# A change to a kernel

A Trainium2 kernel in raw Bass. Each change is traced through the code before it is run; then its result is given, and at the end why.

## The inputs

The reference program's inputs, by name, type and shape:

~~~text
x: float32 [128, 128, 128]
adj: float32 [128, 128, 128]
L0_gnn_epsilon: float32 []
L0_gnn_W1: float32 [128, 512]
L0_gnn_b1: float32 [512]
L0_gnn_rms_weight: float32 [512]
L0_gnn_W2: float32 [512, 128]
L0_gnn_b2: float32 [128]
L0_ffn_W_gat: float32 [128, 16]
L0_ffn_att_src: float32 [4, 4]
L0_ffn_att_dst: float32 [4, 4]
L0_ffn_b_gat: float32 [16]
L0_ffn_ln_gamma: float32 [16]
L0_ffn_ln_beta: float32 [16]
L0_ffn_W1: float32 [4, 128, 256]
L0_ffn_b1: float32 [4, 256]
L0_ffn_W2: float32 [4, 256, 128]
L0_ffn_b2: float32 [4, 128]
L0_ffn_edge_index: int32 [2, 524288]
L1_gnn_W: float32 [128, 128]
L1_gnn_a: float32 [256, 1]
L1_ffn_gate_w: float32 [128, 8]
L1_ffn_gate_b: float32 [8]
L1_ffn_W1: float32 [8, 128, 256]
L1_ffn_b1: float32 [8, 256]
L1_ffn_W2: float32 [8, 256, 128]
L1_ffn_b2: float32 [8, 128]
~~~

## The kernel

This version passes the check below. Parts that the changes do not touch are left out, as marked.

~~~python
from contextlib import ExitStack
import concourse.bass as bass
from concourse import mybir
F32 = mybir.dt.float32
U32 = mybir.dt.uint32
I32 = mybir.dt.int32
U16 = mybir.dt.uint16
BF16 = mybir.dt.bfloat16
ALU = mybir.AluOpType
ACT = mybir.ActivationFunctionType
AX = mybir.AxisListType
P = 128
# ... lines 13 to 19 left out
HC = HEADS * CH
ROW = HC + HEADS
TAB = HC + 2 * HEADS
GC = 9
GROUP = GC * P
RING = 4
PARTS = 3
class Scope:
# ... lines 28 to 33 left out
    def sb(self, name, shape, dt=F32):
        return self.ctx.enter_context(self.nc.sbuf_tensor(f"{self.tag}_{name}", shape, dt))
    def bank(self, name):
        return self.ctx.enter_context(self.nc.psum_tensor(f"{self.tag}_{name}", [P, 512], F32))
    def sem(self, name):
        return self.ctx.enter_context(self.nc.semaphore(f"{self.tag}_{name}"))
    def block(self):
        return self.ctx.enter_context(self.nc.Block())
class Done:
    def __init__(self, eng, sem):
        self.eng, self.sem, self.base, self.n = eng, sem, 0, 0
    def link(self, ins):
        self.n += 1
        ins.then_inc(self.sem, 1)
        self.eng.wait_ge(self.sem, self.base + self.n)
    def mark(self, ins):
        self.n += 1
        ins.then_inc(self.sem, 1)
    def wait(self):
        self.eng.wait_ge(self.sem, self.base + self.n)
# ... lines 54 to 62 left out
class Sorter:
    def __init__(self, v, own, bufs):
        self.me, self.v, self.bufs = Done(v, own), v, bufs
    def exchange(self, pos, lo, n, d, first=False, directed=False):
        v, me = self.v, self.me
        src, dst = self.bufs[pos][:, lo:lo + n], self.bufs[1 - pos][:, lo:lo + n]
        if directed:
            s = src.rearrange("p (a q t d) -> p a q t d", q=2, t=2, d=d)
            o = dst.rearrange("p (a q t d) -> p a q t d", q=2, t=2, d=d)
            for q in range(2):
                plain, negated = s[:, :, q, q, :], s[:, :, q, 1 - q, :]
                me.mark(v.scalar_tensor_tensor(out=o[:, :, q, 0, :], in0=negated, scalar=-1.0, in1=plain,
# ... lines 75 to 77 left out
                if q == 0:
                    me.mark(last)
# ... lines 80 to 82 left out
        if first:
            me.mark(v.scalar_tensor_tensor(out=o[:, :, 0, :], in0=s[:, :, 1, :], scalar=-1.0, in1=s[:, :, 0, :],
# ... lines 85 to 87 left out
        me.mark(v.tensor_tensor(o[:, :, 0, :], s[:, :, 0, :], s[:, :, 1, :], ALU.min))
        return v.tensor_tensor(o[:, :, 1, :], s[:, :, 0, :], s[:, :, 1, :], ALU.max)
def sort_edges(nc, edge_index, sorted_src, sorted_dst, tables, nodes):
# ... lines 91 to 97 left out
    with Scope(nc, "sort") as s:
# ... lines 99 to 108 left out
        ident = s.sb("ident", [P, P])
# ... lines 110 to 132 left out
        banks = [s.bank(f"bank{k}") for k in range(8)]
# ... lines 134 to 138 left out
        turned = s.sem("turned")
# ... lines 140 to 183 left out
        def _(pool):
            pool.memset(no_src[:, :], 0).then_inc(consts, 1)
            pool.memset(no_dst[:, :], 2 * CLASS).then_inc(consts, 1)
            pool.memset(ident[:, :], 0.0).then_inc(consts, 1)
            pool.memset(ones[:, :], 1.0).then_inc(consts, 1)
            pool.memset(sum_to_last[:, :], 0.0).then_inc(consts, 1)
            pool.iota(iota_p[:, :], [[0, 1]], base=0, channel_multiplier=1,
                      allow_small_or_imprecise_dtypes=True).then_inc(consts, 1)
            pool.iota(odd[:, :], [[0, 1]], base=0, channel_multiplier=1).then_inc(consts, 1)
            pool.iota(block_no[:, :], [[0, P]], base=0, channel_multiplier=1,
                      allow_small_or_imprecise_dtypes=True).then_inc(consts, 1)
            pool.iota(bound_row[:, :], [[P, 2 * blocks]], base=0, channel_multiplier=0,
                      allow_small_or_imprecise_dtypes=True).then_inc(consts, 1)
            pool.iota(bound_col[:, :], [[CLASS, 2]], base=0, channel_multiplier=P,
                      allow_small_or_imprecise_dtypes=True).then_inc(consts, 1)
            pool.iota(iota_g[:, :], [[1, gmax]], base=0, channel_multiplier=0,
                      allow_small_or_imprecise_dtypes=True).then_inc(consts, 1)
            pool.wait_ge(consts, 11)
            pool.affine_select(out=first_to_last[:, :], in_=ident[:, :], compare_op=ALU.not_equal, fill=1.0,
                               base=P - 1, pattern=[[-1, P]], channel_multiplier=1).then_inc(consts, 1)
            pool.affine_select(out=shift_up[:, :], in_=ident[:, :], compare_op=ALU.not_equal, fill=1.0,
                               base=-1, pattern=[[-1, P]], channel_multiplier=1).then_inc(consts, 1)
            pool.affine_select(out=upto[:, :], in_=ones[:, :], compare_op=ALU.is_ge, fill=0.0,
                               base=0, pattern=[[1, P]], channel_multiplier=-1).then_inc(consts, 1)
            pool.memset(sum_to_last[:, P - 1:P], 1.0).then_inc(consts, 1)
            pool.wait_ge(consts, 15)
            pool.affine_select(out=ident[:, :], in_=ident[:, :], compare_op=ALU.not_equal, fill=1.0,
                               base=0, pattern=[[-1, P]], channel_multiplier=1).then_inc(consts, 1)
        @block.tensor
        def _(pe):
            pe.wait_ge(consts, 16)
            for t in range(turns):
                keys = bufs[holds[t]]
                for h in range(2):
                    pe.wait_ge(half_ready, 2 * t + h + 1)
                    for q in range(4):
                        for c in range(4):
                            at = P * (16 * h + 4 * q + c)
                            mm = pe.transpose(banks[4 * h + q][:, P * c:P * c + P], keys[:, at:at + P], ident[:, :])
                        mm.then_inc(pe_turned, 1)
            pe.wait_ge(below_ready, 1)
            pe.matmul(banks[0][:, 0:2 * blocks], ones[:, :], below[:, :], start=True, stop=True)
            for u in range(2):
                mm = pe.matmul(banks[1][:, u:u + 1], below[:, P * u:P * u + P], ones[:, 0:1], start=True, stop=True)
            mm.then_inc(rows_summed, 1)
# ... lines 229 to 254 left out
        def _(act):
            n = 0
            for t in range(turns):
                keys = bufs[1 - holds[t]]
                for h in range(2):
                    for q in range(4):
                        n += 1
                        at = 512 * (4 * h + q)
                        act.wait_ge(pe_turned, n)
                        act.activation(keys[:, at:at + 512], banks[4 * h + q][:, :], ACT.Copy).then_inc(turned, 1)
        @block.vector
        def _(v):
# ... lines 267 to 271 left out
            me.mark(v.tensor_scalar(cls[:, :], src[:, :], float(nodes - 1), float(CLASS), ALU.is_equal, ALU.mult))
            me.mark(v.tensor_scalar(bufs[0][:, :], dst[:, :], float(nodes), float(2 * CLASS), ALU.is_ge, ALU.mult))
            me.mark(v.tensor_single_scalar(odd[:, :], odd[:, :], 1, ALU.bitwise_and))
            me.wait()
            me.mark(v.tensor_scalar(sign[:, 0:1], odd[:, :], -2.0, 1.0, ALU.mult, ALU.add))
            me.mark(v.tensor_scalar(sign[:, 1:2], odd[:, :], 2.0, -1.0, ALU.mult, ALU.add))
# ... lines 278 to 284 left out
            for t in range(2):
                me.mark(v.tensor_scalar(keys[:, :, t], made[:, :, t], sign[:, t:t + 1], None, ALU.mult))
# ... lines 287 to 295 left out
            def stages(pos, h, distances, directed=False, first=False):
                for n, d in enumerate(distances):
                    ins = sorter.exchange(pos, h * half, half, d, first=first and n == 0,
                                          directed=directed and n == 0)
                    pos ^= 1
                    if n < len(distances) - 1:
                        me.link(ins)
                return pos, ins
            for h in range(2):
                after, ins = stages(pos, h, [1 << j for j in reversed(range(row_bits - 1))])
                ins.then_inc(half_ready, 1)
            pos = after
            assert pos == holds[0]
            t = 0
            for k in levels:
                for h in range(2):
                    v.wait_ge(turned, 8 * t + 4 * h + 4)
                    after, ins = stages(1 - holds[t], h, [1 << j for j in reversed(range(k - row_bits))],
                                        directed=k < bits, first=True)
                    me.link(ins)
                pos = after
                me.link(sorter.exchange(pos, 0, cols, half))
                pos ^= 1
                for h in range(2):
                    after, ins = stages(pos, h, [P << j for j in reversed(range(4))])
                    ins.then_inc(half_ready, 1)
                t += 1
                assert after == holds[t]
                for h in range(2):
                    v.wait_ge(turned, 8 * t + 4 * h + 4)
                    after, ins = stages(1 - holds[t], h, [1 << j for j in reversed(range(7))])
                    ins.then_inc(half_ready, 1)
                t += 1
                assert after == holds[t]
            v.wait_ge(half_ready, 2 * turns + 2)
            ints = bufs[1 - final][:, :].bitcast(I32)
            me.mark(v.tensor_single_scalar(ints, bufs[final][:, :].bitcast(I32), LOW_BITS, ALU.logical_shift_right))
# ... lines 333 to 339 left out
            me.mark(v.tensor_scalar(bufs[1 - final][:, :], cls[:, :], float(2 * CLASS), 0.0, ALU.is_lt, ALU.add,
                                    accum_out=valid[:, :]))
            v.wait_ge(rows_summed, 1)
            v.tensor_scalar(row_of[:, :], banks[0][:, 0:2 * blocks], iota_p[:, 0:1], None, ALU.is_equal)\
                .then_inc(row_ready, 1)
            me.mark(v.tensor_copy(before_n[:, :], banks[1][:, 0:2]))
# ... lines 346 to 359 left out
            for u in range(2):
                ins = v.tensor_scalar(begin_diag[:, u, :], ident[:, :], begin[:, u:u + 1], None, ALU.mult)
                if u == 0:
                    me.mark(ins)
            ins.then_inc(diag_ready, 1)
# ... lines 365 to 368 left out
            for u in range(2):
                ins = v.tensor_scalar(offset[:, u, :], spans[:, :], end[:, u:u + 1], 0.0, ALU.is_lt, ALU.add,
                                      accum_out=n_win[:, u:u + 1])
                if u == 0:
                    me.mark(ins)
            ins.then_inc(n_ready, 1)
            v.wait_ge(first_done, 1)
            me.mark(v.memset(tables["first"][:, :, blocks:], n_edges))
            me.mark(v.tensor_copy(tables["first"][:, :, 0:blocks],
                                  banks[3][:, 0:2 * blocks].rearrange("p (u b) -> p u b", u=2)))
            v.wait_ge(n_summed, 1)
            me.mark(v.tensor_copy(upto_n[:, :], banks[1][:, 0:2]))
            me.mark(v.tensor_reduce(end[:, 0:1], banks[2][:, 0:2], AX.X, ALU.max))
            me.wait()
            me.mark(v.tensor_tensor(before_n[:, :], upto_n[:, :], n_win[:, :], ALU.subtract))
            me.mark(v.tensor_scalar(tables["count"][:, :], end[:, 0:1], 1.0, None, ALU.max))
# ... lines 385 to 388 left out
            for u in range(2):
                me.mark(v.tensor_scalar(offset[:, u, :], iota_g[:, :], upto_n[:, u:u + 1], None, ALU.is_lt))
# ... lines 391 to 396 left out
            for u in range(2):
                v.wait_ge(tables_done, u + 1)
                me.mark(v.tensor_scalar(tables["more"][:, u, :], banks[4 + 2 * u][:, 0:gmax], float(n_edges), None,
                                        ALU.add))
                me.mark(v.tensor_copy(tables["block"][:, u, :], banks[5 + 2 * u][:, 0:gmax]))
# ... lines 402 to 407 left out
        me.link(v.scalar_tensor_tensor(out=work, in0=work, scalar=-0.5, in1=x, op0=ALU.mult, op1=ALU.mult))
        me.link(v.scalar_tensor_tensor(out=y, in0=work, scalar=1.5, in1=y, op0=ALU.add, op1=ALU.mult))
def norm_rows(v, me, turn, src, stats, mv, rstd, out):
    v.sem_inc(turn, 1)
    for j in range(TB):
        me.mark(v.bn_stats(stats[:, j, :], src[j]))
    me.wait()
    v.sem_inc(turn, 1)
    for j in range(TB):
        me.mark(v.bn_aggr(mv[:, j, 0:2], stats[:, j, :]))
# ... lines 418 to 420 left out
    for j in range(TB):
        ins = v.tensor_scalar(out[:, j, :], src[j], mv[:, j, 0:1], rstd[:, j:j + 1], ALU.subtract, ALU.mult)
    return ins
def gin_layer(nc, x, adj, w, keep):
    tiles = x.shape[0]
# ... lines 426 to 429 left out
    with Scope(nc, "gin") as s:
        ident = s.sb("ident", [P, P])
# ... lines 432 to 452 left out
        b_h = [s.bank(f"b_h{k}") for k in range(TB)]
        b_ht = [s.bank(f"b_ht{k}") for k in range(2)]
        b_adj = b_agg = b_xt = s.bank("b_turn")
        b_o = b_p = s.bank("b_o")
# ... lines 457 to 485 left out
        def _(sp):
# ... lines 487 to 491 left out
            def load(t0, k):
                sp.dma_start(adj_sb[:, k, :, :], av[:, bass.ds(t0, TB), :]).then_inc(arrived[k], 16)
                sp.dma_start(x_keep[:, bass.ds(t0, TB), :], xv[:, bass.ds(t0, TB), :]).then_inc(arrived[k], 16)
            for k in range(2):
                load(k * TB, k)
            with sp.Fori(0, groups // 2 - 1) as i:
# ... lines 498 to 501 left out
        def _(pool):
            pool.memset(ident[:, :], 0.0).then_inc(consts, 1)
            pool.wait_ge(consts, 1)
            pool.affine_select(out=ident[:, :], in_=ident[:, :], compare_op=ALU.not_equal, fill=1.0,
                               base=0, pattern=[[-1, P]], channel_multiplier=1).then_inc(consts, 1)
        @block.tensor
        def _(pe):
            pe.wait_ge(weights, 16 * 7)
            pe.wait_ge(consts, 2)
            with pe.Fori(0, groups // 2) as i:
                for k in range(2):
                    g = 2 * i + k
                    pe.wait_ge(arrived[k], 32 * i + 32)
                    for j in range(TB):
                        mm = pe.transpose(b_adj[:, P * j:P * j + P], adj_sb[:, k, j, :], ident[:, :])
                    mm.then_inc(adj_turned, 1)
                    pe.wait_ge(adj_ready, g + 1)
                    pe.wait_ge(xn_ready, g + 1)
                    for j in range(TB):
                        mm = pe.matmul(b_agg[:, P * j:P * j + P], xn[:, j, :], adj_t[:, j, :],
                                       start=True, stop=True)
                    mm.then_inc(agg_done, 1)
# ... lines 524 to 526 left out
                    def turn_hidden(j):
# ... lines 528 to 530 left out
                        for c in range(HK):
                            mm = pe.transpose(b_ht[j % 2][:, P * c:P * c + P], hb[:, j, P * c:P * c + P],
                                              ident[:, :])
                        mm.then_inc(h_turned, 1)
                    turn_hidden(0)
                    for j in range(TB):
# ... lines 537 to 539 left out
                        for c in range(HK):
                            mm = pe.matmul(b_o[:, P * j:P * j + P], ht[:, j % 2, P * c:P * c + P], w2[:, c, :],
                                           start=(c == 0), stop=(c == HK - 1))
                        mm.then_inc(out_done, 1)
                    pe.wait_ge(norm_ready, g + 1)
                    for j in range(TB):
                        mm = pe.transpose(b_xt[:, P * j:P * j + P], xn[:, j, :], ident[:, :])
                    mm.then_inc(x_turned, 1)
                    pe.wait_ge(xt_kept, g + 1)
                    for j in range(TB):
                        mm = pe.matmul(b_p[:, HC * j:HC * j + HC], xt[:, j, :], wg[:, :], start=True, stop=True)
                    mm.then_inc(proj_done, 1)
        @block.scalar
        def _(act):
            act.wait_ge(weights, 16 * 7)
            with act.Fori(0, groups) as g:
                act.wait_ge(agg_done, g + 1)
                act.activation(flat(agg_t[:, :, :]), b_agg[:, :], ACT.Copy).then_inc(agg_ready, 1)
# ... lines 558 to 565 left out
                act.activation(flat(xt[:, :, :]), b_xt[:, :], ACT.Copy).then_inc(xt_ready, 1)
                act.activation(flat(xt_keep[:, bass.ds(g * TB, TB), :]), b_xt[:, :], ACT.Copy).then_inc(xt_kept, 1)
        @block.vector
        def _(v):
# ... lines 570 to 573 left out
            with v.Fori(0, groups // 2) as i:
                for k in range(2):
                    g = 2 * i + k
                    me.base, me.n = per * g, 0
                    src = x_keep[:, bass.ds(g * TB, TB), :]
# ... lines 579 to 581 left out
                    v.scalar_tensor_tensor(
                        out=adj_t[:, :, :], in0=over(ident[:, :].unsqueeze(1), [P, TB, P]),
# ... lines 584 to 605 left out
                    v.tensor_copy(proj_keep[:, bass.ds(g * TB, TB), 0:HC],
                                  b_p[:, 0:TB * HC].rearrange("p (a b) -> p a b", a=TB)).then_inc(proj_kept, 1)
                    n = me.n
            assert n == per, n
def edge_attention(nc, w, sorted_src, sorted_dst, tables, table, keep):
    tiles = keep["x"].shape[1]
# ... lines 612 to 616 left out
    E = CH
    LOOK = PARTS * HEADS
    SUM = PARTS * ROW
    with Scope(nc, "att") as s:
        ident = s.sb("ident", [P, P])
        iota_b = s.sb("iota_b", [P, P], BF16)
        node_no = s.sb("node_no", [P, 2, tiles + RING])
        base_no = s.sb("base_no", [P, tiles + RING])
# ... lines 625 to 628 left out
        beta = s.sb("beta", [P, HC])
        self_e = s.sb("self_e", [P, tiles, HEADS])
        hub_e = s.sb("hub_e", [P, tiles, HEADS])
        far = s.sb("far", [P, tiles, HEADS])
        rest = hub_e
        far_parts = s.sb("far_parts", [P, tiles + 1, PARTS, HEADS], BF16)
        hub_row = s.sb("hub_row", [P, TAB])
        hub = s.sb("hub", [P, tiles + RING])
        more_hub = s.sb("more_hub", [P, tiles])
        work = s.sb("work", [P, tiles, 2])
        small = s.sb("small", [P, tiles])
        small2 = s.sb("small2", [P, tiles])
        rs = s.sb("rs", [P, tiles])
        top = s.sb("top", [P, HEADS])
        top_sb = s.sb("top_sb", [P, HEADS])
        idx = s.sb("idx", [P, RING, GC], I32)
# ... lines 645 to 650 stand in the diff
        got = s.sb("got", [P, RING, GC, TAB])
        oh = s.sb("oh", [P, 2, GC, P], BF16)
        oht = s.sb("oht", [P, 2, GC, P], BF16)
        look = s.sb("look", [P, GC, HEADS])
        msg = s.sb("msg", [P, GC, ROW])
        left = s.sb("left", [P, GC, ROW])
        parts = s.sb("parts", [P, 2, GC, PARTS, ROW], BF16)
        added = s.sb("added", [P, ROW])
        more_count = s.sb("more_count", [P, 1])
        space = [a[:, :, :, :].rearrange("p k c n -> p (k c n)").bitcast(F32) for a in (oh, oht)]
        scores, *pick = [a.rearrange("p (t f) -> p t f", f=E) for a in
# ... lines 662 to 669 stand in the diff
        top_all = s.sem("top_all")
        shifted = s.sem("shifted")
        exps_done = s.sem("exps_done")
        table_out = s.sem("table_out")
        hub_in = s.sem("hub_in")
        more_in = s.sem("more_in")
# ... lines 676 to 681 stand in the diff
        more_free = s.sem("more_free")
        rows_in = [s.sem(f"rows_in{k}") for k in range(RING)]
        wide_in = [s.sem(f"wide_in{k}") for k in range(2)]
        gathered = [s.sem(f"gathered{k}") for k in range(RING)]
        turn = s.sem("turn")
        turn_s = s.sem("turn_s")
# ... lines 688 to 693 stand in the diff
        sum_done = s.sem("sum_done")
        diff_ready = s.sem("diff_ready")
        diff_exp = s.sem("diff_exp")
        block = s.block()
        rounds = tiles // RING
        def rows_at(array, at):
            return array[bass.ds(at, GROUP), :].rearrange("(p c) o -> p (c o)", p=P)
        def wide_at(at):
            return sorted_dst[bass.ds(at, GROUP), :].rearrange("n o -> o n").broadcast_to([P, GROUP])
        def count_of(eng):
            return eng.value_load(tables["count"][0:1, 0:1], min_val=1, max_val=gmax)
        @block.sync
        def _(sp):
            for dst, src, n in ((att_src, "att_src", HC), (att_dst, "att_dst", HC), (b_gat, "b_gat", HC),
                                (gamma, "ln_gamma", HC), (beta, "ln_beta", HC)):
                sp.dma_start(dst[:, :], rows_of(w[src], n)).then_inc(weights, 16)
            sp.wait_ge(exps_done, 2)
            sp.dma_start(table.rearrange("(t n) f -> n t f", n=P), hk[:, :, :]).then_inc(table_out, 16)
            sp.wait_ge(table_out, 16)
            sp.dma_start(hub_row[:, :], table[nodes - 1:nodes, :].broadcast_to([P, TAB])).then_inc(hub_in, 16)
            n = count_of(sp)
            with sp.Fori(0, n) as g:
                at = [sp.value_load(more[0:1, u, bass.ds(g, 1)], min_val=0, max_val=n_edges) for u in range(2)]
                sp.wait_ge(more_free, g + 1)
# ... lines 718 to 747 stand in the diff
                    sp.sem_inc(turn_s, 1)
                    sp.wait_ge(gathered[k], (16 * GC) * i + 16 * GC)
                    sp.sem_inc(turn_s, 1)
                    rows(later, k)
# ... lines 752 to 758 stand in the diff
            pool.iota(iota_b[:, :], [[1, P]], base=0, channel_multiplier=0,
                      allow_small_or_imprecise_dtypes=True).then_inc(consts, 1)
            pool.iota(node_no[:, :, :], [[CLASS, 2], [P, tiles + RING]], base=0, channel_multiplier=1,
                      allow_small_or_imprecise_dtypes=True).then_inc(consts, 1)
            pool.iota(base_no[:, :], [[P, tiles + RING]], base=0, channel_multiplier=0,
                      allow_small_or_imprecise_dtypes=True).then_inc(consts, 1)
            pool.wait_ge(consts, 4)
            pool.affine_select(out=ident[:, :], in_=ident[:, :], compare_op=ALU.not_equal, fill=1.0,
                               base=0, pattern=[[-1, P]], channel_multiplier=1).then_inc(consts, 1)
            pool.wait_ge(top_ready, 1)
            pool.partition_all_reduce(top_sb[:, :], top[:, :], P, bass.bass_isa.ReduceOp.max).then_inc(top_all, 1)
            pool.wait_ge(table_out, 16)
            def gather(k, done):
                for c in range(GC):
                    pool.indirect_dma_start(
                        out=got[:, k, c, :], out_offset=None, in_=table,
                        in_offset=bass.IndirectOffsetOnAxis(ap=idx[:, k, c:c + 1].bitcast(U32), axis=0))\
                        .then_inc(done, 16)
            n = count_of(pool)
            with pool.Fori(0, n) as g:
                pool.wait_ge(more_in, 32 * g + 32)
                pool.sem_inc(turn, 1)
                gather(0, more_got)
                pool.wait_ge(more_got, (16 * GC) * g + 16 * GC)
                pool.sem_inc(turn, 1)
            pool.wait_ge(more_free, n + 1)
            for k in range(RING - 1):
                pool.wait_ge(rows_in[k], 32)
                pool.sem_inc(turn, 1)
                gather(k, gathered[k])
            with pool.Fori(0, rounds) as i:
                for k in range(RING):
                    m = (k + RING - 1) % RING
                    pool.wait_ge(rows_in[m], 32 * i + (32 if k == 0 else 64))
                    pool.wait_ge(msg_ready, RING * i + k + 1)
                    pool.sem_inc(turn, 1)
                    gather(m, gathered[m])
            for k in range(RING):
                pool.wait_ge(gathered[k], (16 * GC) * rounds + (16 * GC if k < RING - 1 else 0))
                pool.sem_inc(turn, 1)
        @block.tensor
        def _(pe):
            pe.wait_ge(consts, 5)
            def look_up(blk, k, bank, done):
                for c in range(GC):
                    mm = pe.matmul(bank[:, LOOK * c:LOOK * c + LOOK], oht[:, k, c, :],
                                   far_parts[:, bass.ds(blk, 1), :, :].rearrange("p o a h -> p (o a h)"),
                                   start=True, stop=True)
                mm.then_inc(done, 1)
            def scatter(k, bank, done):
                for c in range(GC):
                    mm = pe.matmul(bank[:, 0:SUM], oh[:, k % 2, c, :],
# ... lines 811 to 833 stand in the diff
            act.activation(hk[:, :, HC + HEADS:TAB], hk[:, :, HC:HC + HEADS], ACT.Exp, scale=SLOPE)\
                .then_inc(exps_done, 1)
            act.wait_ge(exps_done, 1)
# ... lines 837 to 842 stand in the diff
        def _(v):
# ... lines 844 to 849 stand in the diff
            me.link(v.tensor_tensor(prod[:, :, :], h, over(att_src[:, :].unsqueeze(1), T3), ALU.mult))
            me.link(v.tensor_reduce(near_e, prod[:, :, :].rearrange("p t (h c) -> p t h c", c=CH), AX.X, ALU.add))
            v.tensor_reduce(top[:, :], near_e.rearrange("p t h -> p h t"), AX.X, ALU.max).then_inc(top_ready, 1)
            me.link(v.tensor_tensor(prod[:, :, :], h, over(att_dst[:, :].unsqueeze(1), T3), ALU.mult))
            me.link(v.tensor_reduce(far[:, :, :], prod[:, :, :].rearrange("p t (h c) -> p t h c", c=CH),
                                    AX.X, ALU.add))
            v.wait_ge(top_all, 1)
            top_b = over(top_sb[:, :].unsqueeze(1), T2)
            v.tensor_tensor(near_e, near_e, top_b, ALU.subtract).then_inc(shifted, 1)
            me.link(v.tensor_tensor(far[:, :, :], far[:, :, :], top_b, ALU.add))
            v.tensor_single_scalar(far[:, :, :], far[:, :, :], 0.0, ALU.max).then_inc(shifted, 1)
            me.mark(v.memset(hub[:, :], 0.0))
            me.mark(v.memset(more_hub[:, :], 0.0))
            me.mark(v.memset(far_parts[:, tiles:tiles + 1, :, :], 0.0))
            v.wait_ge(exps_done, 3)
            me.link(v.tensor_copy(far_parts[:, 0:tiles, 0, :], far[:, :, :]))
# ... lines 866 to 868 left out
                                    ALU.subtract))
            me.link(v.tensor_tensor(self_e[:, :, :], far_e, far[:, :, :], ALU.mult))
            me.link(v.tensor_tensor(self_e[:, :, :], self_e[:, :, :], near_e, ALU.max))
            me.link(v.tensor_copy(acc[:, :, HC:ROW], self_e[:, :, :]))
            me.link(v.tensor_tensor(acc[:, :, 0:HC].rearrange("p t (h c) -> p t h c", c=CH),
                                    h.rearrange("p t (h c) -> p t h c", c=CH),
                                    over(self_e[:, :, :].unsqueeze(3), [P, tiles, HEADS, CH]), ALU.mult))
            v.wait_ge(hub_in, 16)
            me.link(v.tensor_tensor(hub_e[:, :, :], far[:, :, :], over(hub_row[:, HC + HEADS:TAB].unsqueeze(1), T2),
                                    ALU.mult))
            me.link(v.tensor_tensor(hub_e[:, :, :], hub_e[:, :, :], over(hub_row[:, HC:HC + HEADS].unsqueeze(1), T2),
                                    ALU.max))
            def one_hots(k):
                for c in range(GC):
                    ins = v.tensor_scalar(oh[:, k % 2, c, :], iota_b[:, :], low[:, k % 2, c:c + 1], None, ALU.is_equal)
                return ins
# ... lines 885 to 894 stand in the diff
                                                                                     a=PARTS), AX.X, ALU.add))
                me.link(v.tensor_tensor(look[:, :, :], look[:, :, :], got[:, k, :, HC + HEADS:TAB], ALU.mult))
                me.link(v.tensor_tensor(msg[:, :, HC:ROW], look[:, :, :], got[:, k, :, HC:HC + HEADS], ALU.max))
                me.link(v.tensor_tensor(msg[:, :, 0:HC].rearrange("p c (h f) -> p c h f", f=CH),
                                        got[:, k, :, 0:HC].rearrange("p c (h f) -> p c h f", f=CH),
                                        over(msg[:, :, HC:ROW].unsqueeze(3), [P, GC, HEADS, CH]), ALU.mult))
                me.link(v.tensor_copy(part[:, :, 0, :], msg[:, :, :]))
                me.link(v.tensor_tensor(left[:, :, :], msg[:, :, :], part[:, :, 0, :], ALU.subtract))
                me.link(v.tensor_copy(part[:, :, 1, :], left[:, :, :]))
                return v.tensor_tensor(part[:, :, 2, :], left[:, :, :], part[:, :, 1, :], ALU.subtract)
            def add_sum(blk, bank):
                me.link(v.tensor_reduce(added[:, :], bank[:, 0:SUM].rearrange("p (a f) -> p f a", a=PARTS),
                                        AX.X, ALU.add))
                here = acc[:, bass.ds(blk, 1), :].rearrange("p a f -> p (a f)")
                return v.tensor_tensor(here, here, added[:, :], ALU.add)
            head = me.n
# ... lines 911 to 920 stand in the diff
                me.link(v.tensor_tensor(hub_here, hub_here, more_count[:, :], ALU.add))
                v.wait_ge(more_in, 32 * g + 32)
                me.link(lows(blk[0], 0))
                one_hots(0).then_inc(more_oh, 1)
                v.wait_ge(more_look, g + 1)
                v.wait_ge(more_got, (16 * GC) * g + 16 * GC)
                messages(0, b_d[0]).then_inc(more_msg, 1)
                v.wait_ge(more_sum, g + 1)
# ... lines 929 to 940 stand in the diff
            def plain(i, k):
                b = RING * i + k
                v.wait_ge(rows_in[k], 32 * i + 32)
                lows(b, k).then_inc(low_done, 1)
                v.wait_ge(low_done, b + 1)
                one_hots(k).then_inc(oh_ready, 1)
            def blocks(i, peeled):
# ... lines 948 to 954 stand in the diff
                    if k or not peeled:
                        v.wait_ge(sum_done, b)
                        me.mark(add_sum(b - 1, b_s[(k - 1) % 2]))
# ... lines 958 to 964 stand in the diff
            per = 9 * RING
            with v.Fori(1, rounds) as i:
                me.base, me.n = head + per * (i - 1), 0
                blocks(i, False)
                assert me.n == per, me.n
# ... lines 970 to 977 stand in the diff
            fin.link(v.tensor_tensor(acc[:, :, HC:ROW], acc[:, :, HC:ROW], hub_e[:, :, :], ALU.add))
            for q in range(HEADS):
                part = prod[:, :, CH * q:CH * q + CH]
                fin.link(v.tensor_tensor(part, over(hub_e[:, :, q:q + 1], [P, tiles, CH]),
                                         over(hub_row[:, CH * q:CH * q + CH].unsqueeze(1), [P, tiles, CH]), ALU.mult))
            fin.link(v.tensor_tensor(acc[:, :, 0:HC], acc[:, :, 0:HC], prod[:, :, :], ALU.add))
            acc_h = acc[:, :, 0:HC].rearrange("p t (h c) -> p t h c", c=CH)
            fin.link(v.tensor_scalar(acc[:, :, HC:ROW], acc[:, :, HC:ROW], 1e-16, None, ALU.add))
            fin.link(v.reciprocal(self_e[:, :, :], acc[:, :, HC:ROW]))
            fin.link(v.tensor_tensor(prod[:, :, :].rearrange("p t (h c) -> p t h c", c=CH), acc_h,
                                     over(self_e[:, :, :].unsqueeze(3), [P, tiles, HEADS, CH]), ALU.mult))
            fin.link(v.tensor_tensor(prod[:, :, :], prod[:, :, :], over(b_gat[:, :].unsqueeze(1), T3), ALU.add))
            fin.link(v.tensor_reduce(small[:, :], prod[:, :, :], AX.X, ALU.add))
            fin.link(v.tensor_scalar(small[:, :], small[:, :], 1.0 / HC, None, ALU.mult))
            fin.link(v.tensor_tensor(prod[:, :, :], prod[:, :, :], over(small[:, :].unsqueeze(2), T3), ALU.subtract))
# ... lines 993 to 1013 left out
def top_two(v, me, scores, pick, first, second, work):
    E = scores.shape[2]
    tiles = scores.shape[1]
    BIG = 3.0e38
    found, eq, = work[:, :, 0], work[:, :, 1]
    for r, (mask, best) in enumerate(((pick[0], first), (pick[1], second))):
# ... lines 1020 to 1022 left out
        for e in range(E):
            me.link(v.tensor_tensor(eq, src[:, :, e], best[:, :], ALU.is_equal))
# ... lines 1025 to 1029 left out
def dense_attention(nc, adj, w, keep):
    x_keep, xt_keep, logits_keep = keep["x"], keep["xt"], keep["logits"]
    tiles = x_keep.shape[1]
    groups = tiles // TB
    E = w["gate_w"].shape[1]
    with Scope(nc, "gat") as s:
        ident = s.sb("ident", [P, P])
# ... lines 1037 to 1060 left out
        b_x = s.bank("b_x")
        b_h = s.bank("b_h")
        b_a = s.bank("b_a")
        b_o = s.bank("b_o")
        b_xt = s.bank("b_xt")
        b_p = s.bank("b_p")
# ... lines 1067 to 1093 left out
        def _(sp):
# ... lines 1095 to 1100 left out
            with sp.Fori(0, groups // 2 - 1) as i:
                for k in range(2):
                    sp.wait_ge(adj_used, 2 * i + k + 1)
                    sp.dma_start(adj_sb[:, k, :, :], av[:, bass.ds(2 * TB * i + 2 * TB + k * TB, TB), :])\
                        .then_inc(arrived[k], 16)
        @block.gpsimd
        def _(pool):
            pool.memset(ident[:, :], 0.0).then_inc(consts, 1)
            pool.wait_ge(consts, 1)
            pool.affine_select(out=ident[:, :], in_=ident[:, :], compare_op=ALU.not_equal, fill=1.0,
                               base=0, pattern=[[-1, P]], channel_multiplier=1).then_inc(consts, 1)
            with pool.Fori(0, groups) as g:
                pool.wait_ge(xt2_ready, g + 1)
                pool.tensor_copy(xt_keep[:, bass.ds(g * TB, TB), :], xt[:, :, :]).then_inc(xt_kept, 1)
        @block.tensor
        def _(pe):
            pe.wait_ge(weights, 16 * 5)
            pe.wait_ge(consts, 2)
            with pe.Fori(0, groups) as g:
                pe.wait_ge(xn_ready, g + 1)
                for j in range(TB):
                    mm = pe.transpose(b_x[:, P * j:P * j + P], xn[:, j, :], ident[:, :])
                mm.then_inc(xn_turned, 1)
                pe.wait_ge(xt_ready, g + 1)
                for j in range(TB):
                    mm = pe.matmul(b_h[:, P * j:P * j + P], xt[:, j, :], wh[:, :], start=True, stop=True)
                mm.then_inc(h_done, 1)
                pe.wait_ge(att_ready, g + 1)
                for j in range(TB):
                    mm = pe.transpose(b_a[:, P * j:P * j + P], att[:, j, :], ident[:, :])
                mm.then_inc(att_turned, 1)
                pe.wait_ge(att_t_ready, g + 1)
                for j in range(TB):
                    mm = pe.matmul(b_o[:, P * j:P * j + P], att_t[:, j, :], h[:, j, :], start=True, stop=True)
                mm.then_inc(out_done, 1)
                pe.wait_ge(norm_ready, g + 1)
                for j in range(TB):
                    mm = pe.transpose(b_xt[:, P * j:P * j + P], xn[:, j, :], ident[:, :])
                mm.then_inc(x_turned, 1)
                pe.wait_ge(xt2_ready, g + 1)
                for j in range(TB):
                    mm = pe.matmul(b_p[:, E * j:E * j + E], xt[:, j, :], gw[:, :], start=True, stop=True)
                mm.then_inc(proj_done, 1)
        @block.scalar
        def _(act):
            with act.Fori(0, groups) as g:
                act.wait_ge(xn_turned, g + 1)
                act.wait_ge(xt_kept, g + 1)
                act.activation(flat(xt[:, :, :]), b_x[:, :], ACT.Copy).then_inc(xt_ready, 1)
                act.wait_ge(h_done, g + 1)
                act.activation(flat(h[:, :, :]), b_h[:, :], ACT.Copy).then_inc(h_ready, 1)
                act.wait_ge(max_ready, g + 1)
                for j in range(TB):
                    ins = act.activation(att[:, j, :], lg[:, j, :], ACT.Exp, bias=negmax[:, j:j + 1],
                                         accum_out=den[:, j:j + 1])
                ins.then_inc(att_ready, 1)
                act.wait_ge(att_turned, g + 1)
                act.activation(flat(att_t[:, :, :]), b_a[:, :], ACT.Copy).then_inc(att_t_ready, 1)
# ... lines 1159 to 1161 left out
                act.activation(flat(xt[:, :, :]), b_xt[:, :], ACT.Copy).then_inc(xt2_ready, 1)
        @block.vector
        def _(v):
# ... lines 1165 to 1167 left out
            v.sem_inc(xt_kept, 1)
# ... lines 1169 to 1171 left out
            with v.Fori(0, groups // 2) as i:
                for k in range(2):
                    g = 2 * i + k
                    me.base, me.n = 1 + per * g, 0
                    src = x_keep[:, bass.ds(g * TB, TB), :]
# ... lines 1177 to 1184 left out
                    for j in range(TB):
                        me.mark(v.tensor_scalar(lg[:, j, :], adj_sb[:, k, j, :], 0.0, sc2[:, j:j + 1],
                                                ALU.is_gt, ALU.mult))
                    me.mark(v.tensor_scalar(off[:, :, :], adj_sb[:, k, :, :], 0.0, NEG, ALU.is_le, ALU.mult))
# ... lines 1189 to 1195 left out
                    for j in range(TB):
                        me.mark(v.tensor_scalar(hp[:, j, :], b_o[:, P * j:P * j + P], rden[:, j:j + 1], None,
# ... lines 1198 to 1207 left out
                    v.tensor_tensor(logits_keep[:, bass.ds(g * TB, TB), :],
# ... lines 1209 to 1211 left out
            assert n == per, n
def experts(nc, tag, w, keep, softmax_gates, out):
    W1, b1, W2, b2 = w["W1"], w["b1"], w["W2"], w["b2"]
    E, D, H = W1.shape
    HK = H // P
    x_keep, xt_keep, gates = keep["x"], keep["xt"], keep["gates"]
    tiles = x_keep.shape[1]
    groups = tiles // TB
    N = TB * P
    with Scope(nc, tag) as s:
        ident = s.sb("ident", [P, P])
# ... lines 1223 to 1230 left out
        b_z = [s.bank(f"b_z{k}") for k in range(4)]
        b_y = [s.bank(f"b_y{k}") for k in range(2)]
        b_g = s.bank("b_g")
        b_b = s.bank("b_b")
# ... lines 1235 to 1252 left out
        def _(sp):
# ... lines 1254 to 1258 left out
            if out is not None:
                ov = out.rearrange("t n d -> n t d")
                with sp.Fori(0, groups) as g:
                    sp.wait_ge(y_added, g * E + E)
                    sp.dma_start(ov[:, bass.ds(g * TB, TB), :], x_keep[:, bass.ds(g * TB, TB), :])\
# ... lines 1264 to 1266 left out
        def _(pool):
            pool.memset(ident[:, :], 0.0).then_inc(consts, 1)
            pool.wait_ge(consts, 1)
            pool.affine_select(out=ident[:, :], in_=ident[:, :], compare_op=ALU.not_equal, fill=1.0,
                               base=0, pattern=[[-1, P]], channel_multiplier=1).then_inc(consts, 1)
        @block.tensor
        def _(pe):
            pe.wait_ge(weights, 64)
            pe.wait_ge(consts, 2)
            with pe.Fori(0, groups) as g:
                def up(e):
                    for c in range(HK):
# ... lines 1279 to 1281 left out
                        pe.matmul(b_z[n % 4][:, :], w1[:, e, P * c:P * c + P],
                                  flat(xt_keep[:, bass.ds(g * TB, TB), :]), start=True, stop=True)\
                            .then_inc(z_done, 1)
                def down(e):
# ... lines 1286 to 1288 left out
                    for j in range(TB):
                        for c in range(HK):
                            mm = pe.matmul(b_y[e % 2][:, P * j:P * j + P], hid[e % 2][:, c, P * j:P * j + P],
                                           w2[:, e * HK + c, :], start=(c == 0), stop=(c == HK - 1))
                    mm.then_inc(y_done, 1)
                up(0)
                pe.wait_ge(gate_ready, g + 1)
                for j in range(TB):
                    mm = pe.transpose(b_g[0:E, P * j:P * j + P], gate[:, j, :], ident[:, :])
                mm.then_inc(gate_turned, 1)
                up(1)
                pe.wait_ge(gate_t_ready, g + 1)
                for j in range(TB):
                    mm = pe.matmul(b_b[:, P * j:P * j + P], gate_t[:, P * j:P * j + P], b2r[:, :],
                                   start=True, stop=True)
                mm.then_inc(bias_done, 1)
# ... lines 1305 to 1311 left out
        def _(act):
# ... lines 1313 to 1316 left out
            with act.Fori(0, groups) as g:
# ... lines 1318 to 1326 left out
        def _(v):
# ... lines 1328 to 1347 left out
            with v.Fori(0, groups) as g:
                me.base, me.n = first + per * g, 0
                xs = x_keep[:, bass.ds(g * TB, TB), :]
                v.tensor_copy(gate[:, :, :], gates[:, bass.ds(g * TB, TB), 0:E]).then_inc(gate_ready, 1)
# ... lines 1352 to 1355 left out
                for e in range(E):
                    v.wait_ge(y_done, g * E + e + 1)
                    for j in range(TB):
                        ins = v.scalar_tensor_tensor(out=acc[:, j, :] if e < E - 1 else xs[:, j, :],
                                                     in0=b_y[e % 2][:, P * j:P * j + P], scalar=gate[:, j, e:e + 1],
                                                     in1=acc[:, j, :], op0=ALU.mult, op1=ALU.add)
                        if e < E - 1 and j < TB - 1:
                            me.mark(ins)
                    if e < E - 1:
                        ins.then_inc(y_added, 1)
                        me.wait()
                        v.wait_ge(y_added, g * E + e + 1)
                    else:
                        ins.then_inc(y_added, 1)
                        v.wait_ge(y_added, g * E + e + 1)
                        v.sem_inc(turn, 1)
def network(nc, t, out):
    x, adj = t["x"], t["adj"]
    tiles = x.shape[0]
# ... lines 1375 to 1379 left out
    with Scope(nc, "keep") as s:
        keep = {"gates": s.sb("gates", [P, tiles, CH])}
        gmax = n_edges // GROUP + 1
        tables = {"first": s.sb("first", [P, 2, tiles + RING], I32), "more": s.sb("more", [P, 2, gmax], I32),
# ... lines 1384 to 1428 left out
~~~

## The check

Each version is built for the chip and then run in the instruction-level simulator with its race detector on. The run must end, and the outputs must be finite and agree with the reference within bounds. A version can fail by a data race, a semaphore race, a deadlock, NaN or inf, wrong values, a read of memory that it has not written, or a refusal by the build. The simulator fills memory that was never written with NaN and refuses most reads of bytes that still belong to an earlier tile.

## Change 1, to the kernel above

~~~diff
--- before.py
+++ after.py
@@ -645,6 +645,7 @@
         to = s.sb("to", [P, RING, GC], U16)
         low = s.sb("low", [P, 2, GC])
         wide = s.sb("wide", [P, 2, 2, GROUP], U16)
+        ident_b = s.sb("ident_b", [P, P], BF16)
         prod = wide[:, :, :, :].rearrange("p k u n -> p (k u n)").bitcast(F32)[:, 0:tiles * HC]\
             .rearrange("p (t f) -> p t f", f=HC)
         same = s.sb("same", [P, GROUP], BF16)
@@ -662,8 +663,10 @@
                          (space[0][:, 0:tiles * E], space[0][:, tiles * E:2 * tiles * E], space[1][:, 0:tiles * E])]
         b_d = [s.bank(f"b_d{k}") for k in range(2)]
         b_s = [s.bank(f"b_s{k}") for k in range(2)]
+        b_t = [s.bank(f"b_t{k}") for k in range(3)]
         weights = s.sem("weights")
         consts = s.sem("consts")
+        bf_ready = s.sem("bf_ready")
         own = s.sem("own")
         scored = s.sem("scored")
         top_ready = s.sem("top_ready")
@@ -676,6 +679,8 @@
         more_wide = s.sem("more_wide")
         more_got = s.sem("more_got")
         more_oh = s.sem("more_oh")
+        more_turned = s.sem("more_turned")
+        more_oht = s.sem("more_oht")
         more_look = s.sem("more_look")
         more_msg = s.sem("more_msg")
         more_sum = s.sem("more_sum")
@@ -688,6 +693,7 @@
         low_done = s.sem("low_done")
         hub_done = s.sem("hub_done")
         oh_ready = s.sem("oh_ready")
+        oh_turned = s.sem("oh_turned")
         oht_ready = s.sem("oht_ready")
         look_done = s.sem("look_done")
         msg_ready = s.sem("msg_ready")
@@ -718,30 +724,26 @@
                 sp.sem_inc(turn_s, 1)
                 sp.dma_start(idx[:, 0, :], rows_at(sorted_src, at[0])).then_inc(more_in, 16)
                 sp.dma_start(to[:, 0, :], rows_at(sorted_dst, at[0])).then_inc(more_in, 16)
-                for u in range(2):
-                    sp.dma_start(wide[:, 0, u, :], wide_at(at[u])).then_inc(more_wide, 16)
+                sp.dma_start(wide[:, 0, 1, :], wide_at(at[1])).then_inc(more_wide, 16)
             def at_block(u, b):
                 return sp.value_load(first[0:1, u, bass.ds(b, 1)], min_val=0, max_val=n_edges)
             def rows(at, k):
                 sp.dma_start(idx[:, k, :], rows_at(sorted_src, at)).then_inc(rows_in[k], 16)
                 sp.dma_start(to[:, k, :], rows_at(sorted_dst, at)).then_inc(rows_in[k], 16)
             def wides(at, k):
-                for u in range(2):
-                    sp.dma_start(wide[:, k, u, :], wide_at(at[u])).then_inc(wide_in[k], 16)
+                sp.dma_start(wide[:, k, 1, :], wide_at(at)).then_inc(wide_in[k], 16)
             at = [[at_block(u, b) for u in range(2)] for b in range(RING)]
             sp.wait_ge(more_free, n + 1)
             sp.sem_inc(turn_s, 1)
             for k in range(RING):
                 rows(at[k][0], k)
             for k in range(2):
-                wides(at[k], k)
+                wides(at[k][1], k)
             with sp.Fori(0, rounds) as i:
                 for k in range(RING):
                     b = RING * i + k
-                    soon, later = [at_block(u, b + 2) for u in range(2)], at_block(0, b + RING)
+                    soon, later = at_block(1, b + 2), at_block(0, b + RING)
                     sp.wait_ge(hub_done, b + 2)
-                    sp.sem_inc(turn_s, 1)
-                    sp.wait_ge(oht_ready, b + 1)
                     sp.sem_inc(turn_s, 1)
                     wides(soon, k % 2)
                     sp.wait_ge(low_done, b + 1)
@@ -752,7 +754,7 @@
             for k in range(RING):
                 sp.wait_ge(rows_in[k], 32 * rounds + 32)
             for k in range(2):
-                sp.wait_ge(wide_in[k], 32 * (tiles // 2) + 32)
+                sp.wait_ge(wide_in[k], 16 * (tiles // 2) + 16)
         @block.gpsimd
         def _(pool):
             pool.memset(ident[:, :], 0.0).then_inc(consts, 1)
@@ -811,23 +813,34 @@
                                    parts[:, k % 2, c, :, :].rearrange("p a f -> p (a f)"),
                                    start=(c == 0), stop=(c == GC - 1))
                 mm.then_inc(done, 1)
+            def turn_one_hots(k, done):
+                for c in range(GC):
+                    mm = pe.matmul(b_t[c // 4][:, P * (c % 4):P * (c % 4) + P], oh[:, k % 2, c, :], ident_b[:, :],
+                                   start=True, stop=True)
+                mm.then_inc(done, 1)
+            pe.wait_ge(bf_ready, 1)
             n = count_of(pe)
             with pe.Fori(0, n) as g:
                 pe.wait_ge(more_oh, g + 1)
+                turn_one_hots(0, more_turned)
                 blk = pe.value_load(block_no[0:1, 0, bass.ds(g, 1)], min_val=0, max_val=tiles - 1)
+                pe.wait_ge(more_oht, g + 1)
                 look_up(blk, 0, b_d[0], more_look)
                 pe.wait_ge(more_msg, g + 1)
                 scatter(0, b_s[0], more_sum)
+            pe.wait_ge(oh_ready, 1)
+            turn_one_hots(0, oh_turned)
             pe.wait_ge(oht_ready, 1)
             look_up(0, 0, b_d[0], look_done)
             with pe.Fori(0, rounds) as i:
                 for k in range(RING):
                     b = RING * i + k
+                    pe.wait_ge(msg_ready, b + 2)
+                    scatter(k, b_s[k % 2], sum_done)
+                    pe.wait_ge(oh_ready, b + 2)
+                    turn_one_hots(k + 1, oh_turned)
                     pe.wait_ge(oht_ready, b + 2)
                     look_up(b + 1, (k + 1) % 2, b_d[(k + 1) % 2], look_done)
-                    pe.wait_ge(oh_ready, b + 1)
-                    pe.wait_ge(msg_ready, b + 2)
-                    scatter(k, b_s[k % 2], sum_done)
         @block.scalar
         def _(act):
             act.wait_ge(shifted, 1)
@@ -837,6 +850,21 @@
             act.activation(hk[:, :, HC:HC + HEADS], hk[:, :, HC:HC + HEADS], ACT.Exp).then_inc(exps_done, 1)
             act.wait_ge(shifted, 2)
             act.activation(far[:, :, :], far[:, :, :], ACT.Exp, scale=SLOPE - 1.0).then_inc(exps_done, 1)
+            def keep_turned(k, done):
+                for q in range(3):
+                    ins = act.activation(oht[:, k, 4 * q:min(4 * q + 4, GC), :].rearrange("p c n -> p (c n)"),
+                                         b_t[q][:, 0:P * min(4, GC - 4 * q)], ACT.Copy)
+                ins.then_inc(done, 1)
+            n = count_of(act)
+            with act.Fori(0, n) as g:
+                act.wait_ge(more_turned, g + 1)
+                keep_turned(0, more_oht)
+            act.wait_ge(oh_turned, 1)
+            keep_turned(0, oht_ready)
+            with act.Fori(0, rounds) as i:
+                for k in range(RING):
+                    act.wait_ge(oh_turned, RING * i + k + 2)
+                    keep_turned((k + 1) % 2, oht_ready)
             act.wait_ge(diff_ready, 1)
             act.activation(small2[:, :], small2[:, :], ACT.Exp).then_inc(diff_exp, 1)
         @block.vector
@@ -844,6 +872,7 @@
             me = Done(v, own)
             v.wait_ge(weights, 16 * 5)
             v.wait_ge(consts, 5)
+            v.tensor_copy(ident_b[:, :], ident[:, :]).then_inc(bf_ready, 1)
             h = hk[:, :, 0:HC]
             near_e, far_e = hk[:, :, HC:HC + HEADS], hk[:, :, HC + HEADS:TAB]
             T2, T3 = [P, tiles, HEADS], [P, tiles, HC]
@@ -885,10 +914,6 @@
             def lows(blk, k):
                 return v.tensor_scalar(low[:, k % 2, :], to[:, k, :], base_no[:, bass.ds(blk, 1)], None,
                                        ALU.subtract)
-            def turned_one_hots(blk, k):
-                return v.tensor_scalar(oht[:, k, :, :].rearrange("p c n -> p n c"),
-                                       wide[:, k, 0, :].rearrange("p (n c) -> p n c", c=GC),
-                                       node_no[:, 0, bass.ds(blk, 1)], None, ALU.is_equal)
             def messages(k, bank):
                 part = parts[:, k % 2, :, :, :]
                 me.link(v.tensor_reduce(look[:, :, :], bank[:, 0:GC * LOOK].rearrange("p (c a h) -> p c h a", c=GC,
@@ -911,10 +936,9 @@
             v.sem_inc(more_free, 1)
             n = count_of(v)
             with v.Fori(0, n) as g:
-                me.base, me.n = head + 13 * g, 0
+                me.base, me.n = head + 12 * g, 0
                 blk = [v.value_load(block_no[0:1, u, bass.ds(g, 1)], min_val=0, max_val=tiles - 1) for u in range(2)]
-                v.wait_ge(more_wide, 32 * g + 32)
-                me.mark(turned_one_hots(blk[0], 0))
+                v.wait_ge(more_wide, 16 * g + 16)
                 me.link(v.tensor_scalar(same[:, :], wide[:, 0, 1, :], node_no[:, 1, bass.ds(blk[1], 1)], 0.0,
                                         ALU.is_equal, ALU.add, accum_out=more_count[:, :]))
                 hub_here = more_hub[:, bass.ds(blk[1], 1)]
@@ -929,12 +953,11 @@
                 me.mark(add_sum(blk[0], b_s[0]))
                 me.wait()
                 v.sem_inc(more_free, 1)
-                assert me.n == 13, me.n
-            me.base, me.n = head + 13 * n, 0
-            def turned(i, k):
+                assert me.n == 12, me.n
+            me.base, me.n = head + 12 * n, 0
+            def count_hub(i, k):
                 b = RING * i + k
-                v.wait_ge(wide_in[k % 2], 32 * (2 * i + k // 2 + 1))
-                turned_one_hots(b, k % 2).then_inc(oht_ready, 1)
+                v.wait_ge(wide_in[k % 2], 16 * (2 * i + k // 2 + 1))
                 v.wait_ge(hub_done, b + 1)
                 v.tensor_scalar(same[:, :], wide[:, k % 2, 1, :], node_no[:, 1, bass.ds(b, 1)], 0.0,
                                 ALU.is_equal, ALU.add, accum_out=hub[:, bass.ds(b, 1)]).then_inc(hub_done, 1)
@@ -948,7 +971,7 @@
                 for k in range(RING):
                     b = RING * i + k
                     after = i + (k + 1) // RING, (k + 1) % RING
-                    turned(*after)
+                    count_hub(*after)
                     v.wait_ge(look_done, b + 1)
                     v.wait_ge(gathered[k], (16 * GC) * i + 16 * GC)
                     messages(k, b_d[k % 2]).then_inc(msg_ready, 1)
@@ -958,7 +981,7 @@
                     plain(*after)
             v.sem_inc(msg_ready, 1)
             v.sem_inc(hub_done, 1)
-            turned(0, 0)
+            count_hub(0, 0)
             plain(0, 0)
             blocks(0, True)
             head = me.base + me.n
@@ -970,8 +993,9 @@
             me.base, me.n = head + per * (rounds - 1), 0
             v.wait_ge(sum_done, tiles)
             me.link(add_sum(tiles - 1, b_s[(tiles - 1) % 2]))
+            v.wait_ge(look_done, tiles + 1)
             for k in range(2):
-                v.wait_ge(wide_in[k], 32 * (tiles // 2) + 32)
+                v.wait_ge(wide_in[k], 16 * (tiles // 2) + 16)
             fin = Done(v, s.sem("own2"))
             fin.link(v.tensor_tensor(hub[:, 0:tiles], hub[:, 0:tiles], more_hub[:, :], ALU.add))
             fin.link(v.tensor_tensor(hub_e[:, :, :], hub_e[:, :, :], over(hub[:, 0:tiles].unsqueeze(2), T2), ALU.mult))
~~~

### Trace

1. Hunks in order.
- New SBUF tile `ident_b` (BF16, [128,128], 256 bytes per partition).
- Three banks `b_t`; semaphores `bf_ready`, `more_turned`, `more_oht`, `oh_turned`.
- SP: `wide` now loads only u=1; `more_wide` and `wide_in` rise by 16 per load; the `oht_ready` wait goes; the tail waits are rescaled.
- PE: `turn_one_hots` writes `b_t`; the loop now runs scatter, turn, look-up.
- ACT: `keep_turned` copies `b_t` into `oht`, once per extra group, once up front and once per block.
- DVE: makes `ident_b`, drops `turned_one_hots`, 13 becomes 12, `turned` becomes `count_hub`, and a final wait on `look_done` is added.

2. Banks and operands. The scope prints `b_d` 2, `b_s` 2, `b_t` 3, which is 7 of 8. With GC=9, c=0..3 goes to `b_t[0]`, 4..7 to `b_t[1]`, and 8 to `b_t[2]` columns 0:128. `keep_turned` reads widths `P * min(4, GC - 4 * q)` = 512, 512, 128 and writes chunks 0:4, 4:8, 8:9, the same layout. Each matmul is bf16 by bf16 with N=128 into fp32 PSUM. ACT reads PSUM and writes bf16 to SBUF, which it may.

3. Values. Does the product equal the old `oht`? A matmul gives `lhsT.T @ rhs`, so output [n, p] is `oh[p, c, n]`. `rows_at` places edge p*GC+c at partition p, slot c; the old form read `wide` as `(n c)` with the same edge number. The old test was dst == 128*blk + n; the new one is dst - 128*blk == n. Zeros and ones are exact in bf16. Every `oh` column is written, so no NaN is multiplied by a zero of the identity. Equal.

4. `start=True` on four matmuls in one bank: the Trainium skill's PSUM page says this clears bits over the bank, not data. Each turn is a single matmul on its own columns, so earlier results stay. The scatter chain uses `b_s`, and no turn falls between its nine matmuls.

5. `ident_b` origin. DVE waits `consts` 5 (one memset, three iotas, one select), then copies and increments `bf_ready`. PE waits `bf_ready` 1 before any turn. Written before read.

6. Extra groups. g=0: DVE writes `oh[0]`, `more_oh`=1; PE turns, `more_turned`=1; ACT copies, `more_oht`=1; PE looks up; DVE sends messages; PE scatters; DVE waits `more_sum` 1. For g=1, could ACT overwrite `oht[0]` under the look-up of g=0? ACT waits `more_turned` 2, raised by a matmul behind that look-up, and the TensorE page says matmuls complete in program order. Could PE overwrite `b_t` while ACT reads it? PE passed `pe.wait_ge(more_oht, g + 1)` first, and that increment is on the last of three ACT copies. ACT is strict FIFO per the skill, but does the final increment cover the two earlier copies? Engine-attached updates fire on completion; `att_ready` in `dense_attention` likewise sits on the last of several activations whose outputs PE reads, and that is checked code with the same detector. This holds as far as the printed lines show.

7. Counts for `own` in the extra loop. Same-count link 1, hub add 1, lows 1, `messages` 7, `add_sum` link 1 and mark 1: total 12. The assertion and both bases use 12. In the block loop `per = 9 * RING` is 7+2 per block, and `turned` never counted there.

8. Block loop, start. `msg_ready` and `hub_done` start at 1. `count_hub(0,0)` gives `hub_done` 2, `plain(0,0)` gives `oh_ready` 1. PE turns into `oh_turned` 1; ACT fills `oht[0]`, `oht_ready` 1; look-up makes `look_done` 1.
b=0: DVE needs `look_done` 1, emits `msg_ready` 2. PE waits 2 and scatters, `sum_done` 1. DVE runs `plain` for block 1, `oh_ready` 2; PE waits 2 and turns `oh[1]`, `oh_turned` 2; ACT waits 0+0+2, writes slot 1, `oht_ready` 2; PE looks up, `look_done` 2.
b=1: DVE waits `look_done` 2, sends `msg_ready` 3, then waits `sum_done` 1, already raised. No cycle.
b=5 (i=1, k=1): message count 7, `oh_ready` 7, look-up into slot 0, ACT slot (1+1)%2=0. Consistent.
Last b=tiles-1: turn of the spare block at `oh_ready` tiles+1, `look_done` tiles+1. `k + 1` reaches 4, but `turn_one_hots` takes `k % 2` inside.

9. Does scatter(b) still know `oh[b%2]` is ready? Its own wait on `oh_ready` b+1 is gone. The preceding trip waited `oh_ready` (b-1)+2 = b+1, and for b=0 the prologue waits 1. Ordered.

10. Reuse of `oh`. DVE writes block b+1 into slot (b+1)%2 after `v.wait_ge(sum_done, b)`, so scatter(b-1) is complete, and the turn of b-1 stands ahead of it on PE. In the peeled trip k=0 slot 1 has no earlier reader.

11. Reuse of `oht`, `b_t`, `b_d`, `b_s`. ACT writes `oht` for b+1 after `oh_turned` b+2, behind look-up(b-1) on PE. PE turns b+1 after `oht_ready` b+1, so ACT has left the banks. Look-up(b+1) writes the bank messages(b-1) read; PE has passed `msg_ready` b+2, behind those links. `b_s` of b-2 was read by `add_sum`, whose mark is covered by the links in messages(b).

12. `wide` on SP. Block b+2 overwrites slot b%2 after `hub_done` b+2; with the initial 1, count_hub(b) raises it to b+2. The dropped `oht_ready` wait guarded only the u=0 plane, which nothing reads through `wide` now. Block b waits 16*(2i+k//2+1): block 5 gives 48, the third load of slot 1. Each slot has one load in flight, so partial increments cannot mix. The tail is 1 + tiles/2 loads, 16*(tiles//2)+16. `more_wide` 16*g+16 has one load per g, gated by `more_free`. `soon` is now a scalar and `wides(at[k][1], k)` matches.

13. `prod` aliases all of `wide`. It is written in full before its early reads, and in the finish each use starts with a write after both tail waits. The unloaded plane is not read in between.

14. `scores` and `pick` alias `oh` and `oht`. Removing the DVE writer means DVE no longer owns `oht`. `v.wait_ge(look_done, tiles + 1)` covers the last look-up, the turn before it, and through PE's `oht_ready` wait the last ACT write.

15. ACT neighbours. The Exp on `far` comes before the new loops, and DVE needs it before it makes `far_parts`. `diff_ready` comes after the blocks, so ACT at its end blocks nobody. `count_of(act)` reads a table from an earlier scope, as other engines do. `oht_ready` has ACT as sole incrementer. Lines after 993 are left out.

16. Weighing: no fault found. The riskiest new access is ACT overwriting `oht[(k + 1) % 2]` while look-up(b-1) might still read it; `act.wait_ge(oh_turned, RING * i + k + 2)` with in-order matmul completion closes it. What remains is the unseen SBUF total and the left-out tail. The forecast is a pass.

Verdict before the run: it passes the check (chance of passing: 87 in 100).

### Result

The version passed the check. It also gave the right result on a Trainium2 chip.

## Why change 1 passed

A near version failed with a data race:

~~~text
RaceCondition: Single-core race (core 0)
WRITE(att_oh) without proper synchronization with prior op READ(att_oh) which is PE instruction #5626, but this WRITE is only synchronized with PE instructions through #5625.
Prior Instruction I-3712 :  PE Matmult wait:S[att_oh_ready]>=R[PE_tmp_3699] out=[dt.float32@att_b_t0_set:[[512, 128], [1, 128]]] in=[dt.bfloat16@att_ident_b_set:[[128, 128], [1, 128]], dt.bfloat16@att_oh_set:[[2304, 128], [1, 128]]] start_tensor_calc=True stop_tensor_calc=True tile_size=(128, 128) tile_position=(0, 0) 
[cut]
~~~

From that version to this one:

~~~diff
--- before.py
+++ after.py
@@ -994,4 +994,5 @@
             v.wait_ge(sum_done, tiles)
             me.link(add_sum(tiles - 1, b_s[(tiles - 1) % 2]))
+            v.wait_ge(look_done, tiles + 1)
             for k in range(2):
                 v.wait_ge(wide_in[k], 16 * (tiles // 2) + 16)
~~~

The weak place is the reuse of memory after the block loop. `space` views `oh` and `oht` as fp32, and `scores` and `pick` are cut from it. In the kernel before the change, each PE trip ended with `scatter(k, b_s[k % 2], sum_done)`. `v.wait_ge(sum_done, tiles)` therefore stood behind every PE read of both tiles, and DVE itself wrote `oht`.

The change adds `turn_one_hots(k + 1, oh_turned)` behind the scatter and moves the look-up there. In the last trip `sum_done` reaches `tiles` while the spare block's turn still has to read `oh`, ACT has to write `oht` and the look-up has to read it. `v.wait_ge(look_done, tiles + 1)` closes all three: that look-up follows the turn on PE and waits for `oht_ready` of `tiles + 1`.

The near version lacks only that line. Its message names the reader: PE #5626, a Matmult waiting on `att_oh_ready`, with `att_ident_b_set` as an operand and output in `att_b_t0_set`, so a turn's first matmul. The write is synchronized only through #5625, likely the last scatter matmul. The writer is likely the first DVE write through `scores` or `pick`, in left-out lines. The deciding rule, from the code and the message, is that a wait covers PE work only up to the instruction that raises it.

The trace in hindsight. The forecast was right. Step 14 decided it: it names the aliases, quotes the new wait and lists the look-up, the turn and the last ACT write. Recounted: 12 own increments per extra group, 9 per block, 48 for block 5, `look_done` at `tiles + 1`. Step 13's "aliases all of `wide`" goes beyond the print, since `prod` takes only `[:, 0:tiles * HC]` of it and HEADS and CH are left out. Step 16 ranked the ACT overwrite in the loop as riskiest, while the near run broke at the end of the loop, which step 14 had closed. Step 13 on the finish and step 15 on `diff_ready` rested partly on left-out lines. The pass settles the unseen SBUF total and that tail for this build, and step 6's question of three ACT copies under one increment for the checker; the chip run gave the right result.

To carry over. When a change reorders an engine's loop so that work follows the increment another engine waits on at the end, check every later reuse of that work's buffers, aliases included, against the loop's new last instruction.
